# A change to a kernel

A Trainium2 kernel in Tile. Each change is traced through the code before it is run; then its result is given, and at the end why.

## The inputs

From the reference program:

~~~python
kernel_name = 'mk_adaln_d1_jaxref_r2_e56152'
_drawn_inputs = setup_inputs
def setup_inputs(seed: int=0):
    np.random.seed(seed)
    _w = jnp.asarray
    def _L0_attn_setup():
        import jax, jax.numpy as jnp
        import numpy as np
        EPS = 1e-12
        key = jax.random.key(seed)
        k1, k2 = jax.random.split(key)
        b, n, d = (4, 2048, 512)
        x = jax.random.normal(k1, (b, n, d), dtype=jnp.float32)
        W_qkva = jax.random.normal(k2, (3 * d, d), dtype=jnp.float32) * 0.02
        gamma = jnp.ones((d,), dtype=jnp.float32)
        return {'x': x, 'W_qkva': W_qkva, 'gamma': gamma}
    _L0_attn_in = _L0_attn_setup()
    def _L0_ffn_setup():
        import jax, jax.numpy as jnp
        import numpy as np
        BLOCK = 16
        _GRID = jnp.array([0.0, 0.5, 1.0, 1.5, 2.0, 3.0, 4.0, 6.0], dtype=jnp.float32)
        _MID = jnp.array([0.25, 0.75, 1.25, 1.75, 2.5, 3.5, 5.0], dtype=jnp.float32)
        def fp4_quant_dequant(x):
            shape = x.shape
            xb = x.reshape(shape[:-1] + (shape[-1] // BLOCK, BLOCK))
            scale = jnp.max(jnp.abs(xb), axis=-1, keepdims=True) / 6.0
            scale = jnp.maximum(scale, jnp.float32(1e-12))
            xn = xb / scale
            idx = jnp.searchsorted(_MID, jnp.abs(xn))
            q = _GRID[idx] * jnp.sign(xn) * scale
            return q.reshape(shape)
        def fp4_linear(x, w):
            xq = fp4_quant_dequant(x)
            wq = fp4_quant_dequant(w)
            return jnp.einsum('bsk,nk->bsn', xq, wq)
        key = jax.random.key(seed)
        k1, k2, k3, k4 = jax.random.split(key, 4)
        H, I = (512, 1408)
        x = jax.random.normal(k1, (4, 2048, H), dtype=jnp.float32)
        w_gate = jax.random.normal(k2, (I, H), dtype=jnp.float32) * 0.02
        w_up = jax.random.normal(k3, (I, H), dtype=jnp.float32) * 0.02
        w_down = jax.random.normal(k4, (H, I), dtype=jnp.float32) * 0.02
        return {'x': x, 'w_gate': w_gate, 'w_up': w_up, 'w_down': w_down}
    _L0_ffn_in = _L0_ffn_setup()
    _L0_c = _w((lambda *s: np.random.randn(*s).astype(np.float32) * 0.05)(2, 512))
    _L0_wmod = _w((lambda *s: np.random.randn(*s).astype(np.float32) * 0.05)(512, 6 * 512) * 512 ** (-0.5))
    _d = {'L0_attn_x': _L0_attn_in['x'], 'L0_attn_W_qkva': _L0_attn_in['W_qkva'], 'L0_attn_gamma': _L0_attn_in['gamma'], 'L0_ffn_w_gate': _L0_ffn_in['w_gate'], 'L0_ffn_w_up': _L0_ffn_in['w_up'], 'L0_ffn_w_down': _L0_ffn_in['w_down'], 'L0_c': _L0_c, 'L0_wmod': _L0_wmod}
    _x0 = _d['L0_attn_x']
    _d['L0_attn_x'] = jax.random.normal(jax.random.fold_in(jax.random.key(seed), 1), (2, 4096, 512), dtype=_x0.dtype)
    del _x0
    return _d
def setup_inputs(seed=0):
    import zlib
    import numpy as np
    out = dict(_drawn_inputs(seed))
    spreads = {'L0_attn_gamma': (1.0, 0.6)}
    factors = {'L0_ffn_w_gate': 2.689}
    for name, (base, spread) in spreads.items():
        noise = np.random.default_rng([zlib.crc32(name.encode()), seed]).standard_normal(out[name].shape)
        drawn = base * np.exp(spread * noise) if base else spread * noise
        out[name] = jnp.asarray(drawn.astype(out[name].dtype))
    for name, factor in factors.items():
        out[name] = (out[name] * factor).astype(out[name].dtype)
    return out
~~~

## The kernel

This version passes the check below. Parts that the changes do not touch are left out, as marked.

~~~python
from contextlib import ExitStack
import concourse.bass as bass
import concourse.tile as tile
from concourse import mybir
from concourse._compat import with_exitstack
F32 = mybir.dt.float32
F16 = mybir.dt.float16
BF16 = mybir.dt.bfloat16
U16 = mybir.dt.uint16
AF = mybir.ActivationFunctionType
ALU = mybir.AluOpType
AX = mybir.AxisListType
PSUM = bass.MemoryType.PSUM
DRAM = bass.MemoryType.DRAM
P = 128
D = 512
KC = D // P
B = 2
N = 4096
INTER = 1408
IC = INTER // P
QB = 16
NBX = D // QB
NBH = INTER // QB
TB = 512
BPB = N // TB
NBLK = B * BPB
NT = B * N // P
CHUNKS = [(0, 512), (512, 1024), (1024, 1408)]
WIDE = [(j, n1 - n0) for j, (n0, n1) in enumerate(CHUNKS)]
TIE = 1.0 + 3.0 * 2.0**-23
UNTIE = 1.0 - 3.0 * 2.0**-23
MAGIC = 2.0**22
FLOOR = 1.25 * MAGIC
WPEAK = 2.0**11
XGAIN = 2.0**8
# ... lines 37 to 49 left out
):
    nc = tc.nc
    V, A, G, T, S = nc.vector, nc.scalar, nc.gpsimd, nc.tensor, nc.sync
    const = ctx.enter_context(tc.tile_pool(name="const", bufs=1))
    work = ctx.enter_context(tc.tile_pool(name="work", bufs=2))
    small = ctx.enter_context(tc.tile_pool(name="small", bufs=3))
    dram = ctx.enter_context(tc.tile_pool(name="dram", bufs=1, space=DRAM))
    psm = ctx.enter_context(tc.tile_pool(name="psm", bufs=1, space=PSUM))
    pst = ctx.enter_context(tc.tile_pool(name="pst", bufs=2, space=PSUM))
    modd = [dram.tile([B, D], F32, name=f"modd_{s}") for s in range(6)]
    def ctile(shape, dtype, name, tag=None):
        return const.tile(shape, dtype, name=name, tag=tag or name)
    def bank(j, shape=(P, TB)):
        return psm.tile(list(shape), F32, name="mm", tag=f"mm{j}")
    def side(shape):
        return pst.tile(list(shape), F32, name="sd", tag="sd")
    mhalf = ctile([P, 4], F32, "mhalf")
    V.memset(mhalf, -0.5)
    phalf = ctile([P, 4], F32, "phalf")
# ... lines 69 to 71 left out
    def blocks(ap):
        return ap.rearrange("p (b k) -> p b k", k=QB)
    def spread(ap, nb):
        return ap.unsqueeze(2).to_broadcast([P, nb, QB])
    def flat(ap):
        return ap.rearrange("p a d -> p (a d)")
    ring = None
    def quant(src, sb, rt, nb, hl, late=False):
        inv = small.tile([P, nb], F32, name="inv", tag=f"inv{nb}", bufs=2)
        V.reciprocal(inv, sb)
        sh = small.tile([P, nb], BF16, name="sh", tag=f"sh{nb}", bufs=2)
        A.activation(sh, sb, AF.Copy, scale=rt)
        yield
        pool, w = (ring, INTER) if nb == NBH else (work, D)
        xn = pool.tile([P, w], F32, name="xn", tag=f"xn{w}", bufs=1)[:, : nb * QB]
        V.tensor_tensor(blocks(xn), blocks(src), spread(inv, nb), ALU.mult)
        sl = small.tile([P, nb], F32, name="sl", tag=f"sl{nb}", bufs=2)
# ... lines 89 to 91 left out
        she = pool.tile([P, w], BF16, name="she", tag=f"she{w}", bufs=1)[:, : nb * QB]
# ... lines 93 to 96 left out
        A.activation(a, xn, AF.Abs, scale=MAGIC)
        if late:
            A.activation(blocks(she), spread(sh, nb), AF.Copy, scale=WPEAK)
        sle = pool.tile([P, w], F16, name="sle", tag=f"sle{w}", bufs=1)[:, : nb * QB]
        A.activation(blocks(sle), spread(sl, nb), AF.Copy, scale=WPEAK)
        yield
        V.scalar_tensor_tensor(out=xn, in0=a, scalar=FLOOR, in1=xn, op0=ALU.max, op1=ALU.add)
        yield
        nq = hl[:, 0, :]
        V.scalar_tensor_tensor(out=nq, in0=a, scalar=FLOOR, in1=xn, op0=ALU.max, op1=ALU.subtract)
# ... lines 107 to 110 left out
    def run(steps):
        for _ in steps:
            pass
    def act_scales(am, nb, gain, ncol, got):
        sb = small.tile([P, nb], F32, name="sb", tag=f"sb{nb}", bufs=2)
        V.tensor_scalar(sb, am, 6e-12, TIE / 6.0, ALU.max, ALU.mult)
        rms = small.tile([P, 1], F32, name="rms", tag=f"rms{nb}")
        V.tensor_reduce(rms, sb, AX.X, ALU.max)
        rt = small.tile([P, 1], F32, name="rt", tag=f"rt{nb}")
        V.reciprocal(rt, rms)
        u = small.tile([P, ncol], F32, name="u", tag=f"u{nb}", bufs=5)
        A.activation(u, gain, AF.Copy, scale=rms)
        got += [sb, rt, u]
    def block_max(am, src):
        V.tensor_reduce(
            am, src.rearrange("p (b k) -> p b k", k=QB), AX.X, ALU.max, apply_absolute_value=True
        )
    def moments(xt):
        st = small.tile([P, 6], F32, name="st", tag="st")
        V.bn_stats(st, xt)
        return st
    def mean_rstd(st):
        mv = small.tile([P, 2], F32, name="mv", tag="mv", bufs=5)
        V.bn_aggr(mv, st)
        rstd = small.tile([P, 1], F32, name="rstd", tag="rstd", bufs=5)
        G.tensor_scalar(rstd, mv[:, 1:2], 1e-5, None, ALU.add)
        G.tensor_tensor(rstd, rstd, mhalf[:, 0:1], ALU.pow)
        return mv[:, 0:1], rstd
    def center(xt, mean, scale):
        h = load_tile()
        V.scalar_tensor_tensor(
            out=h, in0=xt, scalar=mean, in1=scale, op0=ALU.subtract, op1=ALU.mult
        )
        return h
    def shift(h, rstd, by):
        V.scalar_tensor_tensor(out=h, in0=h, scalar=rstd, in1=by, op0=ALU.mult, op1=ALU.add)
    def new_hl():
        return work.tile([P, 2, D], F16, name="hl", tag="hl", bufs=4)
    def load_tile():
        return work.tile([P, D], F32, name="ld", tag="ld", bufs=6)
    pa = ExitStack()
    apool = pa.enter_context(tc.tile_pool(name="apool", bufs=1))
    def atile(shape, dtype, name, bufs=1):
        return apool.tile(shape, dtype, name=name, tag=name, bufs=bufs)
    scratch = [ctile([P, INTER * KC], F32, f"scratch{j}", tag=f"weights{j}") for j in range(3)]
    def piece(j, n, w):
        return scratch[j][:, n * D : (n + w) * D]
    wm = {}
    for s, (j, n) in {1: (0, 0), 0: (0, KC), 2: (1, 0), 3: (1, KC), 4: (0, 0), 5: (0, KC)}.items():
        wm[s] = piece(j, n, KC).rearrange("p (k e) -> p k e", k=KC)
    wq = {divmod(n, 3): piece(2, n, 1) if n < 11 else piece(1, 2 * KC, 1) for n in range(12)}
    cT = atile([P, KC, B], F32, "cT")
    sc = atile([P, KC, B], F32, "sc")
    with nc.allow_non_contiguous_dma(reason="c is 4 KB"):
        for b in range(B):
            S.dma_start(cT[:, :, b], c[b].rearrange("(k p) -> p k", p=P))
    warm = atile([P, 4], F32, "warm")
    A.activation(warm, mhalf, AF.Sigmoid)
    A.activation(sc, cT, AF.Sigmoid)
    V.tensor_mul(sc, sc, cT)
    def load_part(e, part):
        S.dma_start(wq[e, part], w_qkva[part * D + e * P : part * D + (e + 1) * P, :])
    def load_mod(s, pieces=1):
        w = KC // pieces
        for k in range(0, KC, w):
            S.dma_start(
                wm[s][:, k : k + w, :],
                wmod[k * P : (k + w) * P, s * D : (s + 1) * D].rearrange("(k p) e -> p k e", p=P),
            )
    def mod_spread(s, b):
        pm = side((P, D))
        for k in range(KC):
            T.matmul(
                pm,
                sc[:, k, b : b + 1].to_broadcast([P, P]),
                wm[s][:, k, :],
                start=k == 0,
                stop=k == KC - 1,
            )
        return pm
    def mod_rows(s):
        pm = side((P, D))
        for k in range(KC):
            T.matmul(pm[:B, :], sc[:, k, :], wm[s][:, k, :], start=k == 0, stop=k == KC - 1)
        return s, pm[:B, :]
    def mod_columns(s):
        pm = side((P, KC, B))
        for e in range(KC):
            for k in range(KC):
                T.matmul(
                    pm[:, e, :],
                    wm[s][:, k, e * P : (e + 1) * P],
                    sc[:, k, :],
                    start=k == 0,
                    stop=k == KC - 1,
                )
        return pm
    def signed_floor(dst, src, mag):
        A.activation(mag, src, AF.Abs)
        V.tensor_scalar(dst, src, 0.0, 2.0, ALU.is_ge, ALU.mult)
        V.tensor_scalar(mag, mag, 0.25, None, ALU.max)
        V.scalar_tensor_tensor(
            out=dst, in0=dst, scalar=1.0, in1=mag, op0=ALU.subtract, op1=ALU.mult
        )
    def mod_store(s, pm, tag="row"):
        row = apool.tile([B, D], F32, name="row", tag=tag, bufs=1)
        if s == 5:
            signed_floor(row, pm, apool.tile([B, D], F32, name="mag", tag="y", bufs=3))
        else:
            A.activation(row, pm, AF.Copy, bias=1.0 if s in (1, 4) else 0.0)
        G.dma_start(modd[s], row)
    def mod_load(s, b, tag):
        t = ctile([P, D], F32, f"mod{s}_{b}", tag=tag)
        S.dma_start(t, modd[s][b : b + 1, :].to_broadcast([P, D]))
        return t
    gam = ctile([P, D], F32, "gam", tag="mod_gb")
    wqT = atile([P, 2 * KC, 3 * D], F16, "wqT")
    us = atile([P, KC, 3], F32, "us")
    rs = atile([P, KC, 3], F32, "rs")
    gq = atile([P, KC, B], F32, "gq")
    def load_qkva(e):
        for part in (2, 1, 0):
            load_part(e, part)
    def gamma_qkva(e, part, engine=G):
        engine.tensor_tensor(wq[e, part], wq[e, part], gam, ALU.mult)
    def square_qkva(e, part):
        sq = work.tile([P, D], BF16, name="sq", tag="sq", bufs=1)
        A.activation(sq, wq[e, part], AF.Square, accum_out=us[:, e, part : part + 1])
    def inverse_qkva(e, a=0, b=3):
        V.tensor_scalar(rs[:, e, a:b], us[:, e, a:b], 1e-36, 2.0**-28, ALU.max, ALU.mult)
        G.tensor_tensor(rs[:, e, a:b], rs[:, e, a:b], mhalf[:, : b - a], ALU.pow)
    def scale_qkva(e):
        inverse_qkva(e)
        gain_qkva(e)
    def gain_qkva(e):
        V.tensor_scalar(
            us[:, e, :], us[:, e, :], 1e-36, 2.0**-28 / (XGAIN * XGAIN), ALU.max, ALU.mult
        )
        G.tensor_tensor(us[:, e, :], us[:, e, :], phalf[:, :3], ALU.pow)
    whl = {}
    def hi_qkva(e, part, on_act):
        w = wq[e, part]
        hl = whl[e, part] = new_hl()
        rsc = rs[:, e, part : part + 1]
        if on_act:
            A.activation(hl[:, 0, :], w, AF.Copy, scale=rsc)
        else:
            V.tensor_scalar(hl[:, 0, :], w, rsc, None, ALU.mult)
    def lo_qkva(e, part):
        w = wq[e, part]
        hl = whl.pop((e, part))
        r = part * KC + e
        V.scalar_tensor_tensor(
            out=hl[:, 1, :],
            in0=w,
            scalar=rs[:, e, part : part + 1],
            in1=hl[:, 0, :],
            op0=ALU.mult,
            op1=ALU.subtract,
        )
        S.dma_start_transpose(wqT[:, :, r * P : (r + 1) * P], flat(hl))
    PARTS = (2, 1, 0)
    xld, xstat, xh, xrows = {}, {}, {}, {}
    def norm_load(g):
        i, t = divmod(g, KC)
        if i not in xrows:
            xrows[i] = apool.tile([P, KC, D], F32, name="xr", tag="xr", bufs=4)
        xld[g] = xrows[i][:, t, :]
        b, t0 = divmod(g * P, N)
        S.dma_start(xld[g], x[b, t0 : t0 + P, :])
    def norm_moments(g):
        xstat[g] = moments(xld[g])
    def norm_stats(g):
        xstat[g] = mean_rstd(xstat[g])
    def norm_center(g):
        xh[g] = center(xld.pop(g), xstat[g][0], ca[g * P // N])
    def norm_shift(g):
        shift(xh[g], xstat.pop(g)[1], sa[g * P // N])
    def norm_square(g):
        h = xh[g]
        sq = work.tile([P, D], BF16, name="sq", tag="sq", bufs=1)
        ss = small.tile([P, 1], F32, name="ss", tag="ss")
        A.activation(sq, h, AF.Square, accum_out=ss)
        xh[g] = h, ss
    def norm_gain(g, engine=V):
        h, ss = xh[g]
        engine.tensor_scalar(ss, ss, 1e-24, 1.0 / (D * XGAIN * XGAIN), ALU.max, ALU.mult)
        rn = small.tile([P, 1], F32, name="rn", tag="rn")
        G.tensor_tensor(rn, ss, mhalf[:, 0:1], ALU.pow)
        xh[g] = h, rn
    def norm_hi(g):
        h, rn = xh[g]
        hl = new_hl()
        A.activation(hl[:, 0, :], h, AF.Copy, scale=rn)
        xh[g] = h, rn, hl
    def norm_lo(g, xT):
        h, rn, hl = xh.pop(g)
        V.scalar_tensor_tensor(
            out=hl[:, 1, :], in0=h, scalar=rn, in1=hl[:, 0, :], op0=ALU.mult, op1=ALU.subtract
        )
        t = g % KC
        S.dma_start_transpose(xT[:, :, t * P : (t + 1) * P], flat(hl))
    def new_xT():
        return apool.tile([P, 2 * KC, TB], F16, name="xT", tag="xT", bufs=2)
    carry = [None] * KC
    PASSES = [(0, 0), (0, 1), (1, 0)]
    def mix(i, xT, e):
        ps = [bank(3 * (e % 2) + j) for j in range(3)]
        width = P if i == 0 and e == 0 else TB
        for t in range(0, TB, width):
            for pp, part in zip(ps, PARTS):
                r = part * KC + e
                n = 0
                for k in range(KC):
                    for wp, xp in PASSES:
                        T.matmul(
                            pp[:, t : t + width],
                            wqT[:, wp * KC + k, r * P : (r + 1) * P],
                            xT[:, xp * KC + k, t : t + width],
                            start=n == 0,
                            stop=n == 3 * KC - 1,
                        )
                        n += 1
        return i, e, ps
    def gates(i, e, ps):
        sig = apool.tile([P, TB], F32, name="sig", tag="sig", bufs=1)
        A.activation(sig, ps[0], AF.Sigmoid, scale=us[:, e, 2:3])
        return i, e, ps, sig
    def scan(i, e, ps, sig):
        y = apool.tile([P, TB], F32, name="y", tag="y", bufs=3)
        init = 0.0 if i % BPB == 0 else carry[e]
        V.tensor_tensor_scan(out=y, data0=sig, data1=ps[1], initial=init, op0=ALU.mult, op1=ALU.add)
        if i % BPB != BPB - 1:
            cy = small.tile([P, 1], F32, name="cy", tag="cy", bufs=8)
            A.copy(cy, y[:, TB - 1 : TB])
            carry[e] = cy
        return i, e, ps, y
    def read_out(i, e, ps, y):
        b = i // BPB
        V.scalar_tensor_tensor(
            out=y, in0=ps[2], scalar=gq[:, e, b : b + 1], in1=y, op0=ALU.mult, op1=ALU.mult
        )
        return i, e, y
    def halves(i, e, y):
        yh = apool.tile([P, 2, TB], U16, name="yh", tag="yh", bufs=1)
        A.copy(yh, y.bitcast(U16).rearrange("p (t h) -> p h t", h=2))
        yt = apool.tile([P, 2, KC, P], U16, name="yt", tag="yt", bufs=2)
        S.dma_start_transpose(
            yt.rearrange("p h t e -> p (h t) e"), yh.rearrange("p h t -> p (h t)")
        )
        return i, e, y, yt
    def joined(i, e, y, yt):
        A.copy(
            y.bitcast(U16).rearrange("p (t e h) -> p t e h", t=KC, h=2),
            yt.rearrange("p h t e -> p t e h"),
        )
        return i, e, y
    def residual(i, e, y):
        xs = xrows[i][:, :, e * P : (e + 1) * P]
        G.tensor_tensor(xs, xs, y.rearrange("p (t e) -> p t e", t=KC), ALU.add)
        b, t0 = divmod(i * TB, N)
        G.dma_start(
            out[b, t0 : t0 + TB, e * P : (e + 1) * P].rearrange("(t p) d -> p t d", p=P), xs
        )
# ... lines 375 to 379 left out
    def load_rows(w, i):
        wt = load_tile()
        S.dma_start(wt, w[i * P : (i + 1) * P, :])
        return wt
    def load_down(i, j):
        n0, n1 = CHUNKS[j]
        wt = load_tile()[:, : n1 - n0]
        S.dma_start(wt, w_down[i * P : (i + 1) * P, n0:n1])
        return wt
    def weight_max(wt, am, col, first):
        block_max(am, wt)
        V.tensor_scalar(am, am, 6e-12, TIE / 6.0, ALU.max, ALU.mult)
        if first:
            V.tensor_reduce(gsum[:, col : col + 1], am, AX.X, ALU.max)
        else:
            m = small.tile([P, 1], F32, name="gm", tag="gm")
            V.tensor_reduce(m, am, AX.X, ALU.max)
            V.tensor_tensor(gsum[:, col : col + 1], gsum[:, col : col + 1], m, ALU.max)
    gmax = dram.tile([P, 3], F32, name="gmax")
    peaks = []
    def collect_max():
        G.dma_start(gmax, gsum)
    def spread_max():
        gall = apool.tile([P, P, 3], F32, name="gall", tag="row", bufs=1)
        G.dma_start(gall, gmax.unsqueeze(0).to_broadcast([P, P, 3]))
        peaks.append(gall)
    def finish_max():
        gs = small.tile([P, 3], F32, name="gs", tag="gs", bufs=1)
        V.tensor_reduce(gs, peaks.pop().rearrange("p q c -> p c q"), AX.X, ALU.max)
        V.reciprocal(rwk, gs)
        un = UNTIE * UNTIE / (WPEAK * WPEAK)
        V.tensor_scalar(ugu, gs[:, 0:2], un, None, ALU.mult)
        V.tensor_scalar(ud, gs[:, 2:3], un, None, ALU.mult)
    wts = {}
    def weights(name, j, shape):
        if name not in wts:
            wts[name] = ctile(shape, F16, name, tag=f"weights{j}")
        return wts[name]
    def quant_rows(wt, i, am, col):
        dst = weights(("wgT", "wuT")[col], col, [P, 2 * KC, INTER])
        hl = new_hl()
        yield from quant(wt, am, rwk[:, col : col + 1], NBX, hl, late=True)
        S.dma_start_transpose(dst[:, :, i * P : (i + 1) * P], flat(hl))
    def wd_chunk(wp, k):
        j = k * P // 512
        n0, n1 = CHUNKS[j]
        return 2 * (n0 // P) + wp * ((n1 - n0) // P) + k - n0 // P
# ... lines 427 to 430 left out
        hl = new_hl().rearrange("p a d -> p (a d)")[:, : 2 * w]
# ... lines 432 to 455 left out
    def load_units(items):
        got = []
        for kind, arg in items:
            if kind in ("max", "rows"):
                got.append((kind, arg, load_rows(arg[2], arg[0])))
            elif kind in ("maxd", "down"):
                got.append((kind, arg, load_down(*arg)))
            else:
                got.append((kind, arg, None))
        return got
    def prep_gain(e):
        for part in (0, 1):
            V.tensor_tensor(
                gq[:, e, :], gq[:, e, :], us[:, e, part : part + 1].to_broadcast([P, B]), ALU.mult
            )
    qx, x1s, xst, gbs = {}, {}, {}, {}
    mods = {}
    def mods_for(b):
        if b not in mods:
            mods[b] = (mod_load(4, b, f"mod_c{b}"), mod_load(3, b, f"mod_s{b}"))
        return mods[b]
    def load_x1(i):
        x1 = load_tile()
        b, t0 = divmod(i * P, N)
        S.dma_start(x1, out[b, t0 : t0 + P, :])
        return x1
    def stats_x(x1):
        sq = work.tile([P, D], BF16, name="sq", tag="sq", bufs=1)
        nm = small.tile([P, 1], F32, name="nm", tag="nm", bufs=5)
        A.activation(sq, x1, AF.Copy, scale=-1.0 / D, accum_out=nm)
        sq = work.tile([P, D], BF16, name="sq", tag="sq", bufs=1)
        ss = small.tile([P, 1], F32, name="vs", tag="vs")
        A.activation(sq, x1, AF.Square, bias=nm, accum_out=ss)
        rstd = small.tile([P, 1], F32, name="rstd", tag="rstd", bufs=5)
        G.tensor_scalar(rstd, ss, 1.0 / D, 1e-5, ALU.mult, ALU.add)
        G.tensor_tensor(rstd, rstd, mhalf[:, 0:1], ALU.pow)
        return nm, rstd
    def quant_x(i, x1, st):
        scale, by = mods_for(i * P // N)
        nm, rstd = st
        h = x1
        V.scalar_tensor_tensor(out=h, in0=h, scalar=nm, in1=scale, op0=ALU.add, op1=ALU.mult)
# ... lines 498 to 500 left out
        am = small.tile([P, NBX], F32, name="amx", tag="amx")
        block_max(am, h)
        yield
        got = []
        act_scales(am, NBX, ugu, 2, got)
        sb, rt, u = got
        hl = new_hl()
        yield from quant(h, sb, rt, NBX, hl)
        x2T = work.tile([P, 2 * KC, P], F16, name="x2T", tag="x2T", bufs=3)
        S.dma_start_transpose(x2T, flat(hl))
        qx[i] = x2T, u
    class Unit:
        def __init__(self, kind, arg, wt):
            self.kind, self.arg, self.wt = kind, arg, wt
            self.step = 0
            if kind == "rows":
                i, col, _, ams = arg
                self.gen = quant_rows(wt, i, ams[i], col)
            elif kind == "down":
                self.gen = quant_down(wt, *arg)
        def advance(self, pos):
            if self.kind in ("rows", "down"):
                if pos == self.step:
                    next(self.gen, None)
                    self.step += 1
            elif pos == 3:
                if self.kind == "max":
                    i, col, _, ams = self.arg
                    weight_max(self.wt, ams[i], col, i == 0)
                elif self.kind == "maxd":
                    i, j = self.arg
                    weight_max(self.wt, am_d[i][j], 2, self.arg == (0, 0))
                elif self.kind == "collect":
                    collect_max()
                elif self.kind == "spread":
                    spread_max()
                else:
                    finish_max()
                self.step = 7
    ca = [ctile([P, D], F32, "ca0", tag="mod_c0"), None]
    sa = [ctile([P, D], F32, "sa0", tag="mod_s0"), None]
    def start():
        a, b_, c_ = PARTS
        def load_mod_piece(s, k):
            S.dma_start(wm[s][:, k, :], wmod[k * P : (k + 1) * P, s * D : (s + 1) * D])
        load_mod(1, KC)
        norm_load(0)
        S.dma_start(gam, gamma.partition_broadcast(P))
        for k, then in enumerate((PARTS[0], PARTS[1], PARTS[2], None)):
            if then is None:
                norm_load(1)
            else:
                load_part(0, then)
            load_mod_piece(0, k)
        norm_load(2)
        norm_load(3)
        load_qkva(1)
        norm_load(KC)
        pc = mod_spread(1, 0)
        ps = mod_spread(0, 0)
        r1 = mod_rows(1)
        r0 = mod_rows(0)
        norm_moments(0)
        norm_stats(0)
        gamma_qkva(0, a, V)
        A.activation(ca[0], pc, AF.Copy, bias=1.0)
        square_qkva(0, a)
        gamma_qkva(0, b_, V)
        square_qkva(0, b_)
        inverse_qkva(0, a, a + 1)
        norm_center(0)
        gamma_qkva(0, c_, V)
        inverse_qkva(0, b_, b_ + 1)
        hi_qkva(0, a, True)
        square_qkva(0, c_)
        lo_qkva(0, a)
        inverse_qkva(0, c_, c_ + 1)
        hi_qkva(0, b_, True)
        norm_moments(1)
        norm_stats(1)
        lo_qkva(0, b_)
        A.copy(sa[0], ps)
        norm_center(1)
        hi_qkva(0, c_, True)
        norm_shift(0)
        norm_square(0)
        lo_qkva(0, c_)
        norm_gain(0, G)
        norm_shift(1)
        norm_square(1)
        norm_hi(0)
        norm_moments(2)
        norm_moments(3)
        norm_gain(1, G)
        norm_stats(2)
        norm_hi(1)
        norm_stats(3)
        norm_lo(0, xT)
        norm_center(2)
        norm_shift(2)
        norm_square(2)
        norm_lo(1, xT)
        load_mod(2)
        norm_gain(2, G)
        norm_center(3)
        norm_shift(3)
        norm_square(3)
        norm_gain(3, G)
        norm_hi(2)
        gamma_qkva(1, a, V)
        norm_lo(2, xT)
        norm_hi(3)
        gamma_qkva(1, b_, V)
        square_qkva(1, a)
        square_qkva(1, b_)
        norm_lo(3, xT)
        load_qkva(2)
        norm_load(KC + 1)
        inverse_qkva(1, b_, a + 1)
        gamma_qkva(1, c_, V)
        mod_store(*r1, tag="yh")
        square_qkva(1, c_)
        mod_store(*r0)
        hi_qkva(1, a, False)
        inverse_qkva(1, c_, c_ + 1)
        for part in PARTS:
            gamma_qkva(2, part)
        lo_qkva(1, a)
        hi_qkva(1, b_, True)
        norm_moments(KC)
        hi_qkva(1, c_, True)
        lo_qkva(1, b_)
        norm_stats(KC)
        lo_qkva(1, c_)
        norm_load(KC + 2)
        load_qkva(3)
        norm_center(KC)
        for part in PARTS:
            square_qkva(2, part)
        norm_shift(KC)
        norm_square(KC)
        norm_gain(KC, G)
        gain_qkva(0)
        norm_moments(KC + 1)
        inverse_qkva(2)
        norm_stats(KC + 1)
        for part in PARTS:
            hi_qkva(2, part, False)
            lo_qkva(2, part)
        gain_qkva(1)
        gain_qkva(2)
    units, coming = [], []
    gate = rows = None
    joining = []
    NS = NBLK * KC
    MODS = {8: 3, 11: 4, 14: 5}
    plan = [[]] * (KC + 1) + plan
    order = tc.manual_schedule(engines={V.engine, A.engine, G.engine, S.engine, T.engine})
    with order:
        xT = new_xT()
        start()
        for slot in range(NS + 3):
            i, e = divmod(slot, KC)
            if e == 0 and slot < NS:
                if slot:
                    xT = nxT
                nxT = new_xT() if i + 1 < NBLK else None
            units, coming = coming, load_units(plan[slot]) if slot < len(plan) else []
            g = slot + KC
            if g + 3 < NT:
                norm_load(g + 3)
            cur = mix(i, xT, e) if slot < NS else None
            late = rows
            rows = None
            if slot == 0:
                cols = mod_columns(2)
            elif slot in MODS:
                rows = mod_rows(MODS[slot])
            if gate is not None:
                gate = gates(*gate)
            if len(joining) == 2 or slot >= NS + 2:
                residual(*joined(*joining.pop(0)))
            if g < NT:
                norm_hi(g)
            if gate is not None:
                gate = scan(*gate)
            if slot == 1:
                signed_floor(gq, cols, atile([P, KC, B], F32, "mag"))
                prep_gain(0)
            if g + 2 < NT:
                norm_moments(g + 2)
            if gate is not None:
                gate = read_out(*gate)
            if g < NT:
                norm_lo(g, nxT)
            if gate is not None:
                joining.append(halves(*gate))
            if slot == 1:
                for part in PARTS:
                    square_qkva(3, part)
            if g + 2 < NT:
                norm_stats(g + 2)
            for u in units:
                u.advance(1)
# ... lines 705 to 709 left out
            if g + 1 < NT:
                norm_shift(g + 1)
                norm_square(g + 1)
            if slot == 1:
                scale_qkva(3)
                for part in PARTS:
                    hi_qkva(3, part, False)
                    lo_qkva(3, part)
            for u in units:
                u.advance(4)
            coming = [Unit(*c_) for c_ in coming]
            for u in coming:
                u.advance(0)
            if g + 1 < NT:
                norm_gain(g + 1, G)
            if slot == 0:
                for part in PARTS:
                    gamma_qkva(3, part)
            for u in units:
                u.advance(5)
                u.advance(6)
            assert all(u.step == 7 for u in units)
            if 0 < slot < KC:
                prep_gain(slot)
            if slot + 2 in MODS:
                load_mod(MODS[slot + 2])
            if late is not None:
                mod_store(*late)
            if slot == KC + 1:
                ca[1] = mod_load(1, 1, "mod_c1")
                sa[1] = mod_load(0, 1, "mod_s1")
            if slot == NS // 2 + KC:
                mods_for(0)
            if slot == NS // 2 + KC + 2:
                gbs[0] = mod_load(5, 0, "mod_gb")
            if slot in (NS - 6, NS - 5):
                for n in range(2):
                    n += 2 * (slot - NS + 6)
                    x1s[n] = load_x1(n)
            if NS - 5 <= slot < NS - 1:
                n = slot - NS + 5
                xst[n] = stats_x(x1s[n])
                if n in (1, 2):
# ... lines 753 to 757 left out
    ring = ctx.enter_context(tc.tile_pool(name="ring", bufs=2))
    def products(i):
# ... lines 760 to 778 left out
        return pairs, u, ring.tile([P, INTER], F32, name="hid", tag="hid", bufs=2)
    def silu(j, pairs, u, hid):
        w = CHUNKS[j][1] - CHUNKS[j][0]
        sl = ring.tile([P, 512], F32, name="silu", tag="silu")
        A.activation(sl[:, :w], pairs[j][0][:, :w], AF.Silu, scale=u[:, 0:1])
        return sl
    def gated(j, sl, pairs, u, hid):
        n0, n1 = CHUNKS[j]
        V.scalar_tensor_tensor(
            out=hid[:, n0:n1],
            in0=pairs[j][1][:, : n1 - n0],
            scalar=u[:, 1:2],
            in1=sl[:, : n1 - n0],
            op0=ALU.mult,
            op1=ALU.mult,
        )
    def quant_h(i, hid):
        am = small.tile([P, NBH], F32, name="amh", tag="amh")
        block_max(am, hid)
        got = []
        act_scales(am, NBH, ud, 1, got)
        sb, rt, u = got
        hl = ring.tile([P, 2, INTER], F16, name="hhl", tag="hhl", bufs=2)
        yield from quant(hid, sb, rt, NBH, hl)
        hT = ring.tile([P, 2 * IC, P], F16, name="hT", tag="hT", bufs=3)
        S.dma_start_transpose(hT, flat(hl))
        qh[i] = hT, u
# ... lines 806 to 820 left out
    def finish(i, pd, u):
        b, t0 = divmod(i * P, N)
        if b not in gbs:
            t = ring.tile([P, D], F32, name="mod_gb1", tag="mod_gb1", bufs=1)
            S.dma_start(t, modd[5][b : b + 1, :].to_broadcast([P, D]))
            gbs[b] = t
        o = ring.tile([P, D], F32, name="o", tag="o", bufs=3)
        def scaled(d):
            V.scalar_tensor_tensor(
                out=o[:, d], in0=pd[:, d], scalar=u, in1=gbs[b][:, d], op0=ALU.mult, op1=ALU.mult
            )
        if i < NT - 1:
# ... lines 833 to 839 left out
            S.dma_start(out[b, t0 : t0 + P, d], o[:, d])
    LAG, LEAD = 2, 2
    qh = {}
    def step(gen, n=1):
        for _ in range(n):
            if gen is not None:
                next(gen, None)
    with tc.manual_schedule(engines={V.engine, A.engine, G.engine, S.engine, T.engine}):
        h = None
        ended = []
        for i in range(NT):
            last = i == NT - 1
            work_i = products(i)
            downs = [] if i == NT - 2 else [i - LAG - 1, i - LAG] if last else [i - LAG]
            ending, ended = ended, [down(d) for d in downs if d >= 0]
            x = None
            if i + LEAD < NT:
                x = quant_x(i + LEAD, x1s.pop(i + LEAD), xst.pop(i + LEAD))
            if i + LEAD + 2 < NT:
                x1s[i + LEAD + 2] = load_x1(i + LEAD + 2)
            step(x, 2)
            step(h)
            step(h)
            step(h, 2)
            sl = silu(0, *work_i)
            step(x)
            if i + LEAD + 1 < NT and i > 0:
                xst[i + LEAD + 1] = stats_x(x1s[i + LEAD + 1])
            step(x)
            gated(0, sl, *work_i)
            step(x)
            sl = silu(1, *work_i)
            step(x)
# ... lines 873 to 884 left out
        finish(*ended.pop(0))
        ended.append(down(NT - 1))
        for e in ended:
            finish(*e)
_TC = dict(schedule_with_timeline_sim=True)
_INS = [
# ... lines 891 to 899 left out
_OUTS = [((B, N, D), "float32")]
def kernel(**inputs):
    import numpy as _np
    import concourse.bacc as _bacc
    import concourse.tile as _tile
    from concourse import mybir as _mybir
    from concourse.bass_utils import run_bass_kernel_spmd as _run
    nc = _bacc.Bacc("TRN2", target_bir_lowering=False, num_devices=1)
    arrays, args = {}, []
    for name in _INS:
        a = _np.ascontiguousarray(inputs[name])
        arrays[f"in_{name}_dram"] = a
        args.append(
            nc.dram_tensor(
# ... lines 914 to 916 left out
    for i, (shape, dtype) in enumerate(_OUTS):
        dt = _mybir.dt.from_np(_np.dtype(dtype))
        args.append(nc.dram_tensor(f"out_{i}_dram", shape, dt, kind="ExternalOutput").ap())
    with _tile.TileContext(nc, **_TC) as tc:
        tile_adaln_block(tc, *args)
    r = _run(nc, [arrays], core_ids=[0])
    got = tuple(r.results[0][f"out_{i}_dram"] for i in range(len(_OUTS)))
    return got[0]
~~~

## The check

Each version is built for the chip and then run in the instruction-level simulator with its race detector on. The run must end, and the outputs must be finite and agree with the reference within bounds. A version can fail by a data race, a semaphore race, a deadlock, NaN or inf, wrong values, a read of memory that it has not written, or a refusal by the build. The simulator fills memory that was never written with NaN and refuses most reads of bytes that still belong to an earlier tile. Tile gives a tile its slot at its first write; tiles of one tag take their slots in the order in which the code first writes them, while other ready work may be reordered; a deadlock over slots is found when the kernel is built. The race detector takes semaphore waits and drains, with what follows from them, as order. Queue order serves between TensorE's matmuls and transposes, except in the row-tile case below; on another engine it does not order a compute instruction's write after an earlier compute instruction's read, whatever the distance. It also counts as data races, when nothing orders them, two engines on one PSUM bank and 32-partition quadrant, reads included; two matmuls from different row tiles of one tiling mode into one bank and quadrant; and two Pool instructions in which different Q7 cores both read or both write the same 16 partitions, the cores being counted from each operand's start partition. A wait on an engine's compute instruction covers its earlier compute instructions. Most reads of SBUF or PSUM bytes last written under another tensor's name are refused, padding included.

## Change 1, to the kernel above

~~~diff
--- before.py
+++ after.py
@@ -3,6 +3,7 @@
 import concourse.tile as tile
 from concourse import mybir
 from concourse._compat import with_exitstack
+from concourse.masks import make_identity
 F32 = mybir.dt.float32
 F16 = mybir.dt.float16
 BF16 = mybir.dt.bfloat16
@@ -158,9 +159,21 @@
     wm = {}
     for s, (j, n) in {1: (0, 0), 0: (0, KC), 2: (1, 0), 3: (1, KC), 4: (0, 0), 5: (0, KC)}.items():
         wm[s] = piece(j, n, KC).rearrange("p (k e) -> p k e", k=KC)
-    wq = {divmod(n, 3): piece(2, n, 1) if n < 11 else piece(1, 2 * KC, 1) for n in range(12)}
+    def group(e):
+        j, n = (2, 3 * e) if e < 3 else (1, 2 * KC)
+        return piece(j, n, 3).rearrange("p (k f) -> p k f", k=KC)
+    wq = [group(e) for e in range(KC)]
+    spare = piece(2, 9, 2).bitcast(BF16)
+    wsq = spare[:, : KC * 3 * P].rearrange("p (k f) -> p k f", k=KC)
+    diag = spare[:, KC * 3 * P : (KC + 1) * 3 * P].rearrange("p (a f) -> p a f", a=3)
     cT = atile([P, KC, B], F32, "cT")
     sc = atile([P, KC, B], F32, "sc")
+    gT = atile([P, KC], F32, "gT")
+    ident = atile([P, P], BF16, "ident")
+    ones = atile([P, P], BF16, "ones")
+    make_identity(nc, ident)
+    V.tensor_scalar(ident, ident, 1.0 / XGAIN, None, ALU.mult)
+    V.memset(ones, 1.0)
     with nc.allow_non_contiguous_dma(reason="c is 4 KB"):
         for b in range(B):
             S.dma_start(cT[:, :, b], c[b].rearrange("(k p) -> p k", p=P))
@@ -168,8 +181,6 @@
     A.activation(warm, mhalf, AF.Sigmoid)
     A.activation(sc, cT, AF.Sigmoid)
     V.tensor_mul(sc, sc, cT)
-    def load_part(e, part):
-        S.dma_start(wq[e, part], w_qkva[part * D + e * P : part * D + (e + 1) * P, :])
     def load_mod(s, pieces=1):
         w = KC // pieces
         for k in range(0, KC, w):
@@ -223,52 +234,54 @@
         t = ctile([P, D], F32, f"mod{s}_{b}", tag=tag)
         S.dma_start(t, modd[s][b : b + 1, :].to_broadcast([P, D]))
         return t
-    gam = ctile([P, D], F32, "gam", tag="mod_gb")
-    wqT = atile([P, 2 * KC, 3 * D], F16, "wqT")
+    wqT = [atile([P, 2, KC, 3, P], F16, f"wqT{e}") for e in range(KC)]
     us = atile([P, KC, 3], F32, "us")
-    rs = atile([P, KC, 3], F32, "rs")
+    rs = atile([P, KC, 3], BF16, "rs")
     gq = atile([P, KC, B], F32, "gq")
     def load_qkva(e):
-        for part in (2, 1, 0):
-            load_part(e, part)
-    def gamma_qkva(e, part, engine=G):
-        engine.tensor_tensor(wq[e, part], wq[e, part], gam, ALU.mult)
-    def square_qkva(e, part):
-        sq = work.tile([P, D], BF16, name="sq", tag="sq", bufs=1)
-        A.activation(sq, wq[e, part], AF.Square, accum_out=us[:, e, part : part + 1])
-    def inverse_qkva(e, a=0, b=3):
-        V.tensor_scalar(rs[:, e, a:b], us[:, e, a:b], 1e-36, 2.0**-28, ALU.max, ALU.mult)
-        G.tensor_tensor(rs[:, e, a:b], rs[:, e, a:b], mhalf[:, : b - a], ALU.pow)
-    def scale_qkva(e):
-        inverse_qkva(e)
-        gain_qkva(e)
-    def gain_qkva(e):
+        for k in range(0, KC, 2):
+            S.dma_start(wq[e][:, k : k + 2], w_qkva[e][:, k : k + 2])
+    def square_qkva(e, k):
+        A.activation(wsq[:, k, :], wq[e][:, k, :], AF.Square, scale=gT[:, k : k + 1])
+    def sum_qkva(e, ps):
+        for part in range(3):
+            for k in range(KC):
+                T.matmul(
+                    ps[:, part : part + 1],
+                    wsq[:, k, part * P : (part + 1) * P],
+                    ones[:, :1],
+                    start=k == 0,
+                    stop=k == KC - 1,
+                )
+        return ps
+    def inverse_qkva(e, ps):
         V.tensor_scalar(
-            us[:, e, :], us[:, e, :], 1e-36, 2.0**-28 / (XGAIN * XGAIN), ALU.max, ALU.mult
-        )
-        G.tensor_tensor(us[:, e, :], us[:, e, :], phalf[:, :3], ALU.pow)
-    whl = {}
-    def hi_qkva(e, part, on_act):
-        w = wq[e, part]
-        hl = whl[e, part] = new_hl()
-        rsc = rs[:, e, part : part + 1]
-        if on_act:
-            A.activation(hl[:, 0, :], w, AF.Copy, scale=rsc)
-        else:
-            V.tensor_scalar(hl[:, 0, :], w, rsc, None, ALU.mult)
-    def lo_qkva(e, part):
-        w = wq[e, part]
-        hl = whl.pop((e, part))
-        r = part * KC + e
+            us[:, e, :], ps, 1e-36, 2.0**-28 / (XGAIN * XGAIN), ALU.max, ALU.mult
+        )
+        G.tensor_tensor(rs[:, e, :], us[:, e, :], mhalf[:, :3], ALU.pow)
+        V.tensor_tensor(
+            diag,
+            ident.unsqueeze(1).to_broadcast([P, 3, P]),
+            rs[:, e, :].unsqueeze(2).to_broadcast([P, 3, P]),
+            ALU.mult,
+        )
+        V.reciprocal(us[:, e, :], rs[:, e, :])
+    def spread_qkva(e, ps):
+        T.matmul(ps, ones, diag.rearrange("p a f -> p (a f)"), start=True, stop=True)
+        return ps
+    def scale_qkva(e, k, ps):
+        w = wq[e][:, k, :]
         V.scalar_tensor_tensor(
-            out=hl[:, 1, :],
-            in0=w,
-            scalar=rs[:, e, part : part + 1],
-            in1=hl[:, 0, :],
-            op0=ALU.mult,
-            op1=ALU.subtract,
-        )
-        S.dma_start_transpose(wqT[:, :, r * P : (r + 1) * P], flat(hl))
+            out=w, in0=w, scalar=gT[:, k : k + 1], in1=ps, op0=ALU.mult, op1=ALU.mult
+        )
+    def parts_qkva(e, k):
+        return (wqT[e][:, n, k : k + 2].rearrange("p k a f -> p k (a f)") for n in range(2))
+    def hi_qkva(e, k):
+        hi, _ = parts_qkva(e, k)
+        A.copy(hi, wq[e][:, k : k + 2, :])
+    def lo_qkva(e, k):
+        hi, lo = parts_qkva(e, k)
+        V.tensor_tensor(lo, wq[e][:, k : k + 2, :], hi, ALU.subtract)
     PARTS = (2, 1, 0)
     xld, xstat, xh, xrows = {}, {}, {}, {}
     def norm_load(g):
@@ -284,8 +297,8 @@
         xstat[g] = mean_rstd(xstat[g])
     def norm_center(g):
         xh[g] = center(xld.pop(g), xstat[g][0], ca[g * P // N])
-    def norm_shift(g):
-        shift(xh[g], xstat.pop(g)[1], sa[g * P // N])
+    def norm_shift(g, by=None):
+        shift(xh[g], xstat.pop(g)[1], sa[g * P // N] if by is None else by)
     def norm_square(g):
         h = xh[g]
         sq = work.tile([P, D], BF16, name="sq", tag="sq", bufs=1)
@@ -314,24 +327,24 @@
         return apool.tile([P, 2 * KC, TB], F16, name="xT", tag="xT", bufs=2)
     carry = [None] * KC
     PASSES = [(0, 0), (0, 1), (1, 0)]
-    def mix(i, xT, e):
+    def mix(i, xT, e, got):
         ps = [bank(3 * (e % 2) + j) for j in range(3)]
+        got.append((i, e, ps))
         width = P if i == 0 and e == 0 else TB
         for t in range(0, TB, width):
             for pp, part in zip(ps, PARTS):
-                r = part * KC + e
                 n = 0
                 for k in range(KC):
                     for wp, xp in PASSES:
                         T.matmul(
                             pp[:, t : t + width],
-                            wqT[:, wp * KC + k, r * P : (r + 1) * P],
+                            wqT[e][:, wp, k, part, :],
                             xT[:, xp * KC + k, t : t + width],
                             start=n == 0,
                             stop=n == 3 * KC - 1,
                         )
                         n += 1
-        return i, e, ps
+                yield
     def gates(i, e, ps):
         sig = apool.tile([P, TB], F32, name="sig", tag="sig", bufs=1)
         A.activation(sig, ps[0], AF.Sigmoid, scale=us[:, e, 2:3])
@@ -539,116 +552,109 @@
                 self.step = 7
     ca = [ctile([P, D], F32, "ca0", tag="mod_c0"), None]
     sa = [ctile([P, D], F32, "sa0", tag="mod_s0"), None]
-    def start():
-        a, b_, c_ = PARTS
+    def start(first):
         def load_mod_piece(s, k):
             S.dma_start(wm[s][:, k, :], wmod[k * P : (k + 1) * P, s * D : (s + 1) * D])
+        S.dma_start(gT, gamma.rearrange("(k p) -> p k", p=P))
+        load_qkva(0)
+        norm_load(0)
         load_mod(1, KC)
-        norm_load(0)
-        S.dma_start(gam, gamma.partition_broadcast(P))
-        for k, then in enumerate((PARTS[0], PARTS[1], PARTS[2], None)):
-            if then is None:
-                norm_load(1)
-            else:
-                load_part(0, then)
-            load_mod_piece(0, k)
+        load_mod(0, KC)
+        norm_load(1)
         norm_load(2)
         norm_load(3)
         load_qkva(1)
-        norm_load(KC)
+        w0 = sum_qkva(0, bank(3)[:, :3])
         pc = mod_spread(1, 0)
+        b0 = spread_qkva(0, bank(4)[:, : 3 * P])
         ps = mod_spread(0, 0)
         r1 = mod_rows(1)
         r0 = mod_rows(0)
+        for k in range(KC):
+            square_qkva(0, k)
+        inverse_qkva(0, w0)
         norm_moments(0)
         norm_stats(0)
-        gamma_qkva(0, a, V)
         A.activation(ca[0], pc, AF.Copy, bias=1.0)
-        square_qkva(0, a)
-        gamma_qkva(0, b_, V)
-        square_qkva(0, b_)
-        inverse_qkva(0, a, a + 1)
+        for k in range(0, KC, 2):
+            scale_qkva(0, k, b0)
+            scale_qkva(0, k + 1, b0)
+            hi_qkva(0, k)
         norm_center(0)
-        gamma_qkva(0, c_, V)
-        inverse_qkva(0, b_, b_ + 1)
-        hi_qkva(0, a, True)
-        square_qkva(0, c_)
-        lo_qkva(0, a)
-        inverse_qkva(0, c_, c_ + 1)
-        hi_qkva(0, b_, True)
+        for k in range(0, KC, 2):
+            lo_qkva(0, k)
+        norm_shift(0, ps)
+        A.copy(sa[0], ps)
+        norm_square(0)
+        norm_gain(0, G)
         norm_moments(1)
         norm_stats(1)
-        lo_qkva(0, b_)
-        A.copy(sa[0], ps)
         norm_center(1)
-        hi_qkva(0, c_, True)
-        norm_shift(0)
-        norm_square(0)
-        lo_qkva(0, c_)
-        norm_gain(0, G)
+        norm_hi(0)
         norm_shift(1)
         norm_square(1)
-        norm_hi(0)
+        norm_gain(1, G)
         norm_moments(2)
-        norm_moments(3)
-        norm_gain(1, G)
         norm_stats(2)
+        norm_lo(0, xT)
+        load_qkva(2)
+        step(first, 3)
         norm_hi(1)
-        norm_stats(3)
-        norm_lo(0, xT)
+        for k in range(KC):
+            square_qkva(1, k)
         norm_center(2)
+        norm_lo(1, xT)
+        w1 = sum_qkva(1, bank(5)[:, :3])
+        step(first, 3)
         norm_shift(2)
         norm_square(2)
-        norm_lo(1, xT)
-        load_mod(2)
         norm_gain(2, G)
+        load_mod_piece(2, 0)
+        load_mod_piece(2, 1)
+        norm_moments(3)
+        norm_stats(3)
+        norm_hi(2)
         norm_center(3)
+        inverse_qkva(1, w1)
+        b1 = spread_qkva(1, bank(3)[:, : 3 * P])
+        norm_lo(2, xT)
+        load_mod_piece(2, 2)
+        load_mod_piece(2, 3)
+        step(first, 3)
         norm_shift(3)
         norm_square(3)
         norm_gain(3, G)
-        norm_hi(2)
-        gamma_qkva(1, a, V)
-        norm_lo(2, xT)
+        mod_store(*r1, tag="yh")
         norm_hi(3)
-        gamma_qkva(1, b_, V)
-        square_qkva(1, a)
-        square_qkva(1, b_)
+        mod_store(*r0)
+        for k in range(0, KC, 2):
+            scale_qkva(1, k, b1)
+            scale_qkva(1, k + 1, b1)
+            hi_qkva(1, k)
         norm_lo(3, xT)
-        load_qkva(2)
+        norm_load(KC)
+        load_qkva(3)
         norm_load(KC + 1)
-        inverse_qkva(1, b_, a + 1)
-        gamma_qkva(1, c_, V)
-        mod_store(*r1, tag="yh")
-        square_qkva(1, c_)
-        mod_store(*r0)
-        hi_qkva(1, a, False)
-        inverse_qkva(1, c_, c_ + 1)
-        for part in PARTS:
-            gamma_qkva(2, part)
-        lo_qkva(1, a)
-        hi_qkva(1, b_, True)
+        norm_load(KC + 2)
+        step(first, 3)
+        for k in range(KC):
+            square_qkva(2, k)
+        w2 = sum_qkva(2, side((P, 3)))
+        for k in range(0, KC, 2):
+            lo_qkva(1, k)
         norm_moments(KC)
-        hi_qkva(1, c_, True)
-        lo_qkva(1, b_)
         norm_stats(KC)
-        lo_qkva(1, c_)
-        norm_load(KC + 2)
-        load_qkva(3)
+        inverse_qkva(2, w2)
         norm_center(KC)
-        for part in PARTS:
-            square_qkva(2, part)
         norm_shift(KC)
         norm_square(KC)
         norm_gain(KC, G)
-        gain_qkva(0)
         norm_moments(KC + 1)
-        inverse_qkva(2)
         norm_stats(KC + 1)
-        for part in PARTS:
-            hi_qkva(2, part, False)
-            lo_qkva(2, part)
-        gain_qkva(1)
-        gain_qkva(2)
+    def step(gen, n=1):
+        for _ in range(n):
+            if gen is not None:
+                next(gen, None)
     units, coming = [], []
     gate = rows = None
     joining = []
@@ -658,7 +664,6 @@
     order = tc.manual_schedule(engines={V.engine, A.engine, G.engine, S.engine, T.engine})
     with order:
         xT = new_xT()
-        start()
         for slot in range(NS + 3):
             i, e = divmod(slot, KC)
             if e == 0 and slot < NS:
@@ -669,7 +674,16 @@
             g = slot + KC
             if g + 3 < NT:
                 norm_load(g + 3)
-            cur = mix(i, xT, e) if slot < NS else None
+            got = []
+            turns = mix(i, xT, e, got) if slot < NS else None
+            if slot == 0:
+                start(turns)
+            elif slot == 1:
+                spread_ps = spread_qkva(2, side((P, 3 * P)))
+                step(turns, 2)
+            else:
+                step(turns, 3)
+            cur = got[0] if slot < NS else None
             late = rows
             rows = None
             if slot == 0:
@@ -682,6 +696,11 @@
                 residual(*joined(*joining.pop(0)))
             if g < NT:
                 norm_hi(g)
+            if slot == 1:
+                for k in range(KC):
+                    square_qkva(3, k)
+                sum_ps = sum_qkva(3, side((P, 3)))
+                step(turns)
             if gate is not None:
                 gate = scan(*gate)
             if slot == 1:
@@ -695,9 +714,6 @@
                 norm_lo(g, nxT)
             if gate is not None:
                 joining.append(halves(*gate))
-            if slot == 1:
-                for part in PARTS:
-                    square_qkva(3, part)
             if g + 2 < NT:
                 norm_stats(g + 2)
             for u in units:
@@ -710,11 +726,16 @@
             if g + 1 < NT:
                 norm_shift(g + 1)
                 norm_square(g + 1)
-            if slot == 1:
-                scale_qkva(3)
-                for part in PARTS:
-                    hi_qkva(3, part, False)
-                    lo_qkva(3, part)
+            if slot in (1, 2):
+                for k in range(0, KC, 2):
+                    scale_qkva(slot + 1, k, spread_ps)
+                    scale_qkva(slot + 1, k + 1, spread_ps)
+                    hi_qkva(slot + 1, k)
+                for k in range(0, KC, 2):
+                    lo_qkva(slot + 1, k)
+                if slot == 1:
+                    inverse_qkva(3, sum_ps)
+                    spread_ps = spread_qkva(3, side((P, 3 * P)))
             for u in units:
                 u.advance(4)
             coming = [Unit(*c_) for c_ in coming]
@@ -722,9 +743,6 @@
                 u.advance(0)
             if g + 1 < NT:
                 norm_gain(g + 1, G)
-            if slot == 0:
-                for part in PARTS:
-                    gamma_qkva(3, part)
             for u in units:
                 u.advance(5)
                 u.advance(6)
@@ -840,10 +858,6 @@
             S.dma_start(out[b, t0 : t0 + P, d], o[:, d])
     LAG, LEAD = 2, 2
     qh = {}
-    def step(gen, n=1):
-        for _ in range(n):
-            if gen is not None:
-                next(gen, None)
     with tc.manual_schedule(engines={V.engine, A.engine, G.engine, S.engine, T.engine}):
         h = None
         ended = []
@@ -907,7 +921,10 @@
     nc = _bacc.Bacc("TRN2", target_bir_lowering=False, num_devices=1)
     arrays, args = {}, []
     for name in _INS:
-        a = _np.ascontiguousarray(inputs[name])
+        a = _np.asarray(inputs[name])
+        if name == "L0_attn_W_qkva":
+            a = a.reshape(3, KC, P, KC, P).transpose(1, 4, 3, 0, 2).reshape(KC, P, KC, 3 * P)
+        a = _np.ascontiguousarray(a)
         arrays[f"in_{name}_dram"] = a
         args.append(
             nc.dram_tensor(
~~~

### Trace

1. Hunks in order.
 - Import of `make_identity`.
 - `wq` becomes four `[P, KC, 384]` views of `scratch`, with `wsq` and `diag` in a spare piece of `scratch[2]`. New tiles are `gT`, `ident` and `ones`.
 - `load_part` and `gam` go. `wqT` becomes four tiles and `rs` becomes BF16.
 - The qkva helpers become square, sum (PSUM), inverse, spread (PSUM), scale, hi and lo, and the weight transposes go.
 - `norm_shift` gains `by`.
 - `mix` becomes a generator with `got`.
 - `start(first)` is rewritten over banks mm3, mm4, mm5 and tag `sd`, and is called inside slot 0.
 - `step` moves up.
 - Slots 1 and 2 prepare groups 2 and 3.
 - The host permutes W.

2. Views. `scratch[j]` holds 1408*4 = 5632 floats, or 11 pieces of 512. Groups 0 to 2 take pieces 0-8 of `scratch[2]`. Group 3 takes pieces 8-10 of `scratch[1]`, beside wm[2] (0-3) and wm[3] (4-7). The spare is pieces 9-10, or 2048 BF16: `wsq` uses 0-1535 and `diag` 1536-1919. No overlap appears.

3. Space. `wqT` was 8*1536*2 = 24576 bytes. Four tiles of 2*4*3*128*2 = 6144 give 24576 again. `ident`, `ones` and `gT` add about 544 bytes. The full total cannot be formed from the printed lines, and the growth is small.

4. Host layout. `reshape(3, KC, P, KC, P)` is (part, e, f, k, p). The transpose gives (e, p, k, part, f), flattened to (4, 128, 4, 384). `w_qkva[e][:, k : k + 2]` is `[128, 2, 384]`, equal to `wq[e][:, k : k + 2]`. The input channel is on partitions, as `wqT[e][:, wp, k, part, :]` needs for lhsT. The shape given to `dram_tensor` is in left-out lines.

5. Does the scaling cancel? `us` first holds sum*2^-44, and `rs` is its power -0.5, or 2^22/norm, rounded to BF16. `ident` holds 1/256, so `diag` is rs/256, exact in BF16. `ones.T @ diag` puts column f's value on every partition. Weights are scaled by rs/256 and `V.reciprocal(us, rs)` divides by the same rounded rs, leaving w/256 against XGAIN = 256. The old pair was 2^14/norm and norm*2^-22, the same product. FP16 range also holds: a row is scaled to norm 16384, below 65504 even in one element. The BF16 errors in `wsq` move only the common scale.

6. PSUM accumulation in `sum_qkva`. Three groups share one bank, each with start at k = 0. The next start clears the bits and keeps the data (the Trainium skill, PSUM page), and part 0's group has ended before part 1 begins. The output is 3 columns; the spread's is 384 fp32 = 1536 bytes, within one bank.

7. Generator trips. Slot 0 has width 128: 4 column blocks by 3 parts = 12 yields. `step(first, 3)` occurs four times, each after `norm_lo(0)`, `(1)`, `(2)` and `(3)` respectively. Slot 1 runs 2 + 1, and slot 2 and later run 3 at width 512. `got[0]` exists after the first step. `step` is defined before the loop calls `start`. The last turn, slot 31 of each batch included, emits all three parts before its gates at the next slot.

8. Can the start deadlock?
 - TensorE order: w0 (mm3), pc (sd), b0 (mm4), ps (sd), r1, r0.
 - w0 waits for ScalarE squares, which lead that queue after the earlier setup. b0 waits for `inverse_qkva(0, w0)`, first on VectorE in `start`.
 - r1 needs pc released by `A.activation(ca[0], pc...)`; r0 needs ps released by `norm_shift(0, ps)` and `A.copy(sa[0], ps)`. None of these needs r1 or r0.
 - b1 takes mm3 after `inverse` read w0. w1 takes mm5. All are read before slot 1's mix reuses mm3-5.

9. Slots 0 and 1 on tag `sd`, two slots: w2 follows r1, and `cols` follows r0, both stored in `start`. Slot 1's spread 2 follows w2, read by `inverse_qkva(2, w2)`. Sum 3 needs `cols` free, but `signed_floor(gq, cols...)` stands later in the code. Is that a cycle? On ScalarE it follows squares 3 and the carry copy; on VectorE it follows the scan of slot 0, whose matmuls are already issued ahead of sum 3. Squares 3 need only their loads and `wsq`, read by sum 2. TensorE stalls, then moves. Spread 3 then follows `inverse_qkva(3, sum_ps)` and is read in slot 2; the next `sd` tile is at slot 8.

10. Single buffers. `wsq`: squares 1 follow sum 0, squares 2 follow sum 1, squares 3 follow sum 2. `diag`: inverse 3 is issued after spread 2 and inverse 2 after spread 1. Tile adds the waits through these views of one tile. Each region is fully written before its first read.

11. Consumers. `wqT[2]` is written at the end of slot 1, `wqT[3]` in slot 2; mixes read them in slots 2 and 3. `prep_gain(3)` at slot 3 follows inverse 3. `norm_load(7)` now precedes `norm_load(0)`, so row block 1 is written first. Block 4, at slot 9, needs a free `xr` slot; slots come from a free pool and block 0 is released by about slot 7, so it does not depend on block 1.

12. Operands. `scale_qkva` and `norm_shift(0, ps)` each have one PSUM tensor input on VectorE. GpSimd pow touches SBUF only. BF16 matmul pairs match. VectorE and ScalarE reading ps share a bank, which Tile serializes.

13. Gamma load. `S.dma_start(gT, gamma.rearrange("(k p) -> p k", p=P))` has a last DRAM dimension stepping 128 elements. The same pattern for c sits inside `nc.allow_non_contiguous_dma`, while this one does not. The Trainium skill's DMA page says a strided last dimension lowers to one descriptor per element: 512 here. Whether the builder insists on the context is not shown, so this stays a real risk of refusal and not a proven fault.

14. Weighing. No race, wrong layout or cycle was found. The riskiest new access inside the schedule is sum 3 waiting on `cols`, closed because `signed_floor` depends only on slot 0's matmuls. The remaining exposure is the unwrapped strided gamma load. The forecast is a pass, with a build refusal as the main alternative.

Verdict before the run: it passes the check (chance of passing: 64 in 100).

### Result

The version read memory that it had not written, or went out of bounds.

~~~text
RuntimeError: Attempt to read data for sbuf tensor scratch2_89 (id: 12) accessed memory that's uninitialized
~~~

## Trying a fix

The message reports a read of `scratch2_89`, the tile behind `scratch[2]`, where nothing was written. `wsq` and `diag` are views of its pieces 9 and 10. In `start`, `w0 = sum_qkva(0, ...)` precedes the four `square_qkva(0, k)` calls that first write `wsq`, and `b0 = spread_qkva(0, ...)` precedes `inverse_qkva(0, w0)`, which first writes `diag`. Tile takes dependencies in code order, so these reads do not wait for the later writes; instead the writes wait for the reads. Change 1's placement of the `w0` line sets this off, and the `b0` line repeats the slip. Each producer must come before its consumer in the code. Filling the views first would only feed wrong sums. Groups 1 to 3 already have the right order.

~~~diff
--- before.py
+++ after.py
@@ -565,13 +565,13 @@
         norm_load(3)
         load_qkva(1)
+        for k in range(KC):
+            square_qkva(0, k)
         w0 = sum_qkva(0, bank(3)[:, :3])
         pc = mod_spread(1, 0)
+        inverse_qkva(0, w0)
         b0 = spread_qkva(0, bank(4)[:, : 3 * P])
         ps = mod_spread(0, 0)
         r1 = mod_rows(1)
         r0 = mod_rows(0)
-        for k in range(KC):
-            square_qkva(0, k)
-        inverse_qkva(0, w0)
         norm_moments(0)
         norm_stats(0)
~~~

Squares, sum, inverse and spread of group 0 now form a chain in code order, so `wsq` and `diag` are whole before TensorE reads them. Each engine keeps its own instruction order, and no tile is added. The new waits close no cycle: the squares need only loads, and `pc` and `ps` are released without `r1` or `r0`. The remaining risk is a fault that the early stop hid, in values or in a race. Chance of passing: 85 in 100.

The patched version passed the check.

The run confirms that squares before sum 0 and `inverse_qkva(0, w0)` before spread 0 let the kernel pass; the patched version was not run on a chip. The two moves went in together, so neither is proven alone. The patch cures the fault: it adds only true dependencies, gives up no part of the change, and leaves each engine's instruction order as it was.

## Why change 1 failed

Tile derives dependencies from the access history in program order: a read with no earlier writer gets no wait for a write of those bytes, and a later write is ordered behind it. The passing kernel wrote each `square_qkva(0, ...)` before the `inverse_qkva(0, ...)` that used it. A chip would be harmed: sum 0 and spread 0 would use leftover SBUF bytes, so group 0's weights would be scaled by garbage (not run).

The trace in hindsight. Step 8 is the first false step: "w0 waits for ScalarE squares, which lead that queue". It assumed that a wait runs from a read to a write placed later in the code, and repeated this for b0 and `inverse_qkva(0, w0)`. Step 10 then asserted "Each region is fully written before its first read" without listing the first writer of `wsq` and `diag`. For groups 1 to 3 the order is right, which step 10 generalised to group 0.

Step 5's algebra holds. Step 13's suspicion of the strided gamma load did not materialise: the patched version leaves that load unwrapped and passes. Step 14 inherits step 8's error where it says "The remaining exposure is the unwrapped strided gamma load": the reads of `wsq` and `diag` ahead of their first writes remained.

To carry over. When a Tile change adds or moves a producer and its consumer, on one engine or on two, check for every instance that the producer's call stands before the consumer's in program order. A read written first gets no wait on the later write.
